# A change to a kernel

A Trainium2 kernel in raw Bass. Each change is traced through the code before it is run; then its result is given, and at the end why.

## The inputs

From the reference program:

~~~python
kernel_name = 'mk_dlrm_tower_d1_rec_r8_135d03'
~~~

The reference program's inputs, by name, type and shape:

~~~text
dense_ctx: float32 [1024, 16]
ids: int32 [1024, 50]
tbl_0: float32 [1000, 300]
tbl_1: float32 [12500, 300]
tbl_2: float32 [1000, 300]
tbl_3: float32 [1000, 300]
tbl_4: float32 [1250, 300]
tbl_5: float32 [12500, 300]
tbl_6: float32 [1250, 300]
tbl_7: float32 [1000, 300]
tbl_8: float32 [1250, 300]
tbl_9: float32 [12500, 300]
tbl_10: float32 [1000, 300]
tbl_11: float32 [12500, 300]
tbl_12: float32 [1250, 300]
tbl_13: float32 [1250, 300]
tbl_14: float32 [1250, 300]
tbl_15: float32 [1250, 300]
tbl_16: float32 [1000, 300]
tbl_17: float32 [1000, 300]
tbl_18: float32 [12500, 300]
tbl_19: float32 [1000, 300]
tbl_20: float32 [1000, 300]
tbl_21: float32 [1000, 300]
tbl_22: float32 [1250, 300]
tbl_23: float32 [1000, 300]
tbl_24: float32 [1000, 300]
tbl_25: float32 [1000, 300]
tbl_26: float32 [1250, 300]
tbl_27: float32 [1000, 300]
tbl_28: float32 [12500, 300]
tbl_29: float32 [1000, 300]
tbl_30: float32 [1000, 300]
tbl_31: float32 [1250, 300]
tbl_32: float32 [1000, 300]
tbl_33: float32 [1000, 300]
tbl_34: float32 [1000, 300]
tbl_35: float32 [1250, 300]
tbl_36: float32 [1250, 300]
tbl_37: float32 [1250, 300]
tbl_38: float32 [1000, 300]
tbl_39: float32 [1250, 300]
tbl_40: float32 [1000, 300]
tbl_41: float32 [1250, 300]
tbl_42: float32 [1250, 300]
tbl_43: float32 [1250, 300]
tbl_44: float32 [1000, 300]
tbl_45: float32 [1000, 300]
tbl_46: float32 [1250, 300]
tbl_47: float32 [1250, 300]
tbl_48: float32 [1250, 300]
tbl_49: float32 [1250, 300]
r_label_embedding: float32 [1024, 200, 300]
W_top1: float32 [216, 512]
b_top1: float32 [512]
W_top2: float32 [512, 256]
b_top2: float32 [256]
W_top3: float32 [256, 1]
L0_rec_w1: float32 [300, 8]
L0_rec_b1: float32 [8]
L0_rec_w2: float32 [8, 1]
L0_rec_w3: float32 [300, 8]
L0_rec_b3: float32 [8]
L0_rec_w4: float32 [8, 1]
L0_rec_w5: float32 [600, 300]
L0_rec_b5: float32 [300]
L0_rec_w6: float32 [300, 300]
L0_rec_b6: float32 [300]
L0_rec_w7: float32 [44850, 300]
L0_rec_b7: float32 [300]
L0_rec_w8: float32 [600, 300]
L0_rec_b8: float32 [300]
L0_rec_v: float32 [300, 4]
~~~

## The kernel

This version passes the check below. Parts that the changes do not touch are left out, as marked.

~~~python
from contextlib import ExitStack
import numpy as np
import concourse.bass as bass
from concourse import mybir
F32 = mybir.dt.float32
I32 = mybir.dt.int32
ALU = mybir.AluOpType
ACT = mybir.ActivationFunctionType
AX_X = mybir.AxisListType.X
P = 128
BATCH, FIELDS, EMB, LABELS, RANK, HIDDEN = 1024, 50, 300, 200, 4, 8
CTX, TOP1, TOP2 = 16, 512, 256
TILES = BATCH // P
PAD = float(-2 ** 32 + 1)
DISTANCES = EMB // 2
FINE = 5
# ... lines 17 to 21 left out
PHASE_ROWS = [P, P, COARSE * LEFT, 3 * THIRD]
UNITS = sum(n for _, n in PARTS)
CHUNKS = UNITS * FINE
STAGGER = PART_AT[3]
STARTS = [UNITS * (t // 2) + STAGGER * (t % 2) for t in range(TILES)]
# ... lines 27 to 32 stand in the diff
FG = 5
NFG = FIELDS // FG
HALF = 2 * FG
HALVES = NFG
SLAB = 8
SLABS = LABELS // SLAB
# ... lines 39 to 45 stand in the diff
QC, QCN = 120, 2 * EMB // 120
EC, ECN = 100, EMB // 100
ZW = LABELS + CTX
ZC, ZCN = ZW // 2, 2
M1, M2 = TOP1 // P, TOP2 // P
CONSTS, FOLD_CONSTS = 8, 6
FILLS = (FINE + 1) // 2
CHAIN = 8
# ... lines 54 to 64 stand in the diff
    return sum(u % UNITS >= at for at in PART_AT) - 1
def part_count(u):
    return u // UNITS * len(PARTS) + part_of(u)
def phase_of(u):
# ... lines 69 to 76 left out
def hh_at(t):
    return t % 2 * 2 + t // 2 % 2
def gathers(t):
    return 16 * FG * (t // 2 + 1)
def wsums_before(t):
    return sum(DVE0) + (t - 1) * 2 * FIELDS if t else 0
# ... lines 83 to 88 stand in the diff
    dots = [("dots", t, h) for t in range(1, TILES) for h in range(HALVES)]
    rest = [item for t in range(1, TILES) for item in
            [("mask", t, 0), ("normalise", t, 0)] + [("wsums", t, h) for h in range(HALVES)] + [("pooled", t, 0)]]
    slabs = [("slab", t, s) for t in range(TILES) for s in range(SLABS)]
    now = c = abs_tick = normalise_at = 0
    mask_at = {}
# ... lines 95 to 101 stand in the diff
        if switch is not None and n >= switch:
            if n < switch + X_SLOTS:
                return weighed[TILES - 1, HALVES - 1]
# ... lines 105 to 110 stand in the diff
            held = bool(rest) and c > STARTS[rest[0][1]] - 8
            if now >= due and not held:
                now = max(now, ended[c - RING]) + CROSS[len(active(c))]
                begun[c] = max(ended[c - 1], now + 15)
# ... lines 115 to 120 left out
        item, at = None, 1e9
        if rest:
            item, at = rest[0], 0
            kind, t, h = item
            if (kind == "mask" and u < mask_at.get(t, 1e9) or kind == "normalise" and u < normalise_at
                    or kind == "pooled" and t > 1 and u < STARTS[t - 1] - 4):
                at = due
# ... lines 128 to 131 left out
        slab, slab_at = None, 1e9
# ... lines 133 to 184 left out
BEFORE, ITEMS, TAIL, POOL_TICKS, LOADS, SWITCH = plan()
LABELLED = {item[1]: u for u in range(TOTAL) for item in ITEMS[u] if item[::2] == ("slab", SLABS - 1)}
BY_POOL = [(TILES - 1) * SLABS + s for s in range(1, SLABS, 3)]
# ... lines 188 to 190 left out
ROWS_BEFORE, _rows = {}, JUNK
for _item in [("dots", 0, h) for h in range(HALVES)] + BEFORE + [i for u in ITEMS for i in u] + TAIL:
    ROWS_BEFORE[_item] = _rows
# ... lines 194 to 197 left out
    turn, slot = divmod(n - SWITCH + SLOTS, END_SLOTS)
    return slot, turn + (SWITCH // SLOTS if slot < SLOTS else 1)
def schedule():
    at = {}
# ... lines 202 to 213 left out
    late = []
    tops = ("zt", "h1", "h2", "y")
    for t in range(TILES):
        tick = (LABELLED.get(t, TOTAL) + 1) * FINE + 2
        taken = sorted(at)
        while any(tick - 4 < k < tick + 19 for k in taken):
            tick += 1
        if tick + 16 > TOTAL * FINE:
            late.append(t)
# ... lines 223 to 229 stand in the diff
            copies.setdefault(tick - 2, []).append(("f7s", of, 0))
        if name == "fill" and phase_of(of)[0] >= 2:
            copies.setdefault(tick - 2, []).append(("dup", of, n))
# ... lines 233 to 235 left out
def dlrm_tower(nc, ids, tables, labels, ctx_in, w_score, b_rep, w5, w6, b7_in, w7, w8a_in, w8b,
               v_i, v_j, top1, bias1, top2, bias2, top3, ident_in, y_out):
    with ExitStack() as ctx:
        def sb(name, shape, dt=F32):
            return ctx.enter_context(nc.sbuf_tensor(name, shape, dt))
        def ps(name, shape):
            return ctx.enter_context(nc.psum_tensor(name, shape, F32))
        def sem(name):
            return ctx.enter_context(nc.semaphore(name))
        ident = sb("ident", [P, P])
        w5_sb = sb("w5_sb", [QC + 1, QCN, EMB])
        w68 = sb("w68", [EC + 1, ECN, EMB])
        w8_sb = sb("w8_sb", [EC + 1, ECN, EMB])
        top1_sb = sb("top1_sb", [ZC, ZCN, TOP1])
        bias1_sb = sb("bias1_sb", [P, M1])
        top2_sb = sb("top2_sb", [P, M1, TOP2])
        bias2_sb = sb("bias2_sb", [P, M2])
# ... lines 253 to 255 left out
        score_u = sb("score_u", [P, 2, EMB + 1])
# ... lines 257 to 261 left out
        top, ntop, exsum, rsum, top_a, exsum_a, factor = (columns[:, i, :] for i in range(7))
        score = sb("score", [P, 2, 2, FIELDS])
        empty = sb("empty", [P, FIELDS], I32)
        ex = sb("ex", [P, 2, FIELDS])
        qa = sb("qa", [P, 2, 2, EMB])
        q = sb("q", [P, 2 * EMB])
# ... lines 268 to 274 stand in the diff
        big = sb("big", [P, 2 * ECN * P])
        small = sb("small", [P, EMB])
        qt = big[:, 0:QCN * P]
        f7t, ht = (big[:, n * ECN * P:(n + 1) * ECN * P] for n in range(2))
        ones = big[96:P, (QCN - 1) * P:2 * ECN * P]
        h1t = big[:, 0:M1 * P]
        f7s = small[:, 0:EMB]
        zt = small[0:ZC, 0:ZCN * P]
        h2t = small[:, 0:M2 * P]
# ... lines 284 to 287 left out
        at = [0]
# ... lines 289 to 293 left out
        score_w = early(HIDDEN, 2, EMB + 1)
        score_v = early(HIDDEN, 2, P)
        w6t = early(EC, ECN, EMB + 1)
        w8a = early(EC, ECN, EMB)
        b7 = early(EC + 1, ECN, EC + 1)
# ... lines 299 to 307 stand in the diff
        ident_loaded = sem("ident_loaded")
        consts = sem("consts")
        filled = sem("filled")
        g_ready = sem("g_ready")
        ids_loaded = sem("ids_loaded")
        first_ids = sem("first_ids")
        gathered = [[sem(f"gathered{parity}_{j}") for j in range(NFG)] for parity in range(2)]
        abs_done = sem("abs_done")
        rows_done = sem("rows_done")
        exp1_done = sem("exp1_done")
        chain = sem("chain")
        ntop_ready = sem("ntop_ready")
        exp2_done = sem("exp2_done")
        wsum_done = sem("wsum_done")
        diag_ready = sem("diag_ready")
        diag_used = sem("diag_used")
        first_sums = sem("first_sums")
        factor_ready = sem("factor_ready")
        q_ready = sem("q_ready")
        cross_ready = sem("cross_ready")
        w7_loaded = [sem(f"w7_loaded{i}") for i in range(W7_RING)]
        picked_ready = sem("picked_ready")
        coarse_ready = sem("coarse_ready")
        fine_ready = sem("fine_ready")
        chunk_ready = sem("chunk_ready")
        unit_used = sem("unit_used")
        pe_step = sem("pe_step")
        copied = sem("copied")
        out8_ready = sem("out8_ready")
        slab_loaded = [sem(f"slab_loaded{i}") for i in range(END_SLOTS)]
# ... lines 338 to 344 stand in the diff
        def row_of(t, n):
            return lab[:, n, :] if t == 1 and n < LAB_FIELDS else x[:, n, :]
        def slab_place(slot):
            if slot < SLOTS:
                return lab[:, slot * SLAB:(slot + 1) * SLAB, :]
            return x[:, (slot - SLOTS) * SLAB:(slot - SLOTS + 1) * SLAB, :]
        def hh_cols(u, start, *tail):
            tiles = active(u)
            cols = hh[:, bass.ds(hh_at(tiles[0]), 1), bass.ds(start, 1)]
            step = hh_at(tiles[-1]) - hh_at(tiles[0])
            return bass.AP(tensor=cols.tensor, offset=cols.offset,
                           ap=[list(cols.ap[0]), [max(step, 1) * HH, len(tiles)]]
                           + [list(dim) for dim in tail])
# ... lines 358 to 363 stand in the diff
            def copy(self, name, u, n):
                if name == "fill":
                    self.fine += 1
                elif name == "out8":
                    self.out8 += 1
# ... lines 369 to 375 stand in the diff
        def _(sp):
            sp.dma_start(ids_sb[:, 0, :], ids[0:P, :]).then_inc(first_ids, 16)
            sp.dma_start(score_w, w_score).then_inc(score_consts, 16)
            sp.dma_start(score_v, b_rep).then_inc(score_consts, 16)
            sp.dma_start(v_rows[:, 0, :], v_i).then_inc(g_consts, 16)
            sp.dma_start(v_rows[:, 1, :], v_j).then_inc(g_consts, 16)
            sp.dma_start(ident[:], ident_in).then_inc(ident_loaded, 16)
            last = ECN - 1
            for dst, src in ((w6t, w6), (w8a, w8a_in), (w8_sb[0:EC], w8b[0:EC]), (b7[0:EC], b7_in[0:EC]),
                             (w8_sb[EC:EC + 1, last, :], w8b[EC:EC + 1, last, :]),
                             (b7[EC:EC + 1, last, :], b7_in[EC:EC + 1, last, :])):
                sp.dma_start(dst, src).then_inc(fold_consts, 16)
            last = QCN - 1
            for dst, src in ((w5_sb[0:QC], w5[0:QC]), (w5_sb[QC:QC + 1, last, :], w5[QC:QC + 1, last, :]),
                             (top1_sb[:], top1), (top2_sb[:], top2), (bias1_sb[:], bias1),
                             (bias2_sb[:], bias2), (top3_sb[:], top3), (z[:, :, LABELS:ZW], ctx_in)):
                sp.dma_start(dst, src).then_inc(consts, 16)
            for kind, n in LOADS:
                if kind == "w7":
                    if n >= W7_RING:
                        sp.wait_ge(unit_used, n - W7_RING + 1)
                    sp.dma_start(w7_sb[:, n % W7_RING, :], w7[n % UNITS]).then_inc(w7_loaded[n % W7_RING], 16)
# ... lines 398 to 400 left out
                if n < SLOTS:
                    sp.wait_ge(wsum_done, wsums_before(1) + 2 * SLAB * (n + 1))
                elif SWITCH <= n < SWITCH + X_SLOTS:
                    sp.wait_ge(wsum_done, wsums_before(TILES))
                else:
                    held = n - SLOTS if n < SWITCH else n - END_SLOTS
                    if held in BY_POOL:
                        sp.wait_ge(sums_done, SLAB * (BY_POOL.index(held) + 1))
                    else:
                        sp.wait_ge(rows_done, ROWS_BEFORE["slab", held // SLABS, held % SLABS] + SLAB)
                sp.dma_start(slab_place(slot).rearrange("p k e -> p (k e)"),
                             label_rows[t, :, s * SLAB * EMB:(s + 1) * SLAB * EMB]
                             ).then_inc(slab_loaded[slot], 16)
        @block.gpsimd
        def _(pool):
# ... lines 416 to 418 left out
            def gather(t, n):
# ... lines 420 to 422 left out
                ).then_inc(gathered[t % 2][n // FG], 16)
# ... lines 424 to 426 left out
            pool.wait_ge(copied, ECN + 1)
            for n in range(LAB_FIELDS):
                gather(1, n)
            pool.wait_ge(wsum_done, sum(DVE0))
# ... lines 431 to 436 stand in the diff
                        pool.wait_ge(wsum_done, wsums_before(t - 1) + 2 * FG * (n // FG + 1))
                    gather(t, n)
            for t in (TILES - 2, TILES - 1):
                for j in range(NFG):
                    pool.wait_ge(gathered[t % 2][j], gathers(t))
            pool.wait_ge(out8_ready, TILES)
            row8 = out8[:, (TILES - 1) % OUT8, :]
            row8 = bass.AP(tensor=row8.tensor, offset=row8.offset,
                           ap=[list(row8.ap[0]), [0, SLAB], [1, EMB]])
            for n in BY_POOL:
                slot, loads = slab_slot(n)
                pool.wait_ge(slab_loaded[slot], 16 * loads)
                pool.tensor_tensor(slab_place(slot), slab_place(slot), row8, ALU.mult).then_inc(multiplied, 1)
        @block.vector
        def _(dve):
            dve.memset(ones, 1.0).then_inc(filled, 1)
            dve.memset(pads[:], PAD).then_inc(filled, 1)
            for r in range(JUNK):
                dve.memset(junk[:, r, :], 0.0).then_inc(rows_done, 1)
            dve.wait_ge(filled, 2)
            dve.wait_ge(copied, 1)
            def make_g():
                dve.wait_ge(g_consts, 32)
                dve.tensor_tensor(v_rows[:, 0, :], v_rows[:, 0, :], v_rows[:, 1, :],
                                  ALU.mult).then_inc(g_ready, 1)
                dve.wait_ge(g_ready, 1)
                dve.tensor_reduce(g_all[:], v_rows[:, 0, :].rearrange("p (n r) -> p n r", r=RANK),
                                  AX_X, ALU.add).then_inc(g_ready, 1)
            def row(count, in0, in1, out):
                dve.wait_ge(rows_done, count - JUNK + 1)
                dve.scalar_tensor_tensor(junk[:, count % JUNK, :], in0, 1.0, in1, ALU.mult, ALU.mult,
                                         accum_out=out).then_inc(rows_done, 1)
# ... lines 469 to 476 left out
            def mask(t):
                dve.wait_ge(abs_done, FIELDS * (t + 1))
# ... lines 479 to 487 left out
                dve.tensor_scalar(ntop, top, -1.0, None, ALU.mult).then_inc(ntop_ready, 1)
            def normalise(t):
# ... lines 490 to 492 left out
                for head in range(2):
                    dve.tensor_scalar(ex[:, head, :], ex[:, head, :], rsum[:, head:head + 1], None,
                                      ALU.mult).then_inc(chain, 1)
                then(t, 8)
            def weigh(t, k, n, head, part):
                if k < 4:
                    dve.tensor_scalar(part, row_of(t, n), ex[:, head, n:n + 1], None,
                                      ALU.mult).then_inc(wsum_done, 1)
                else:
                    dve.wait_ge(wsum_done, wsums_before(t) + k - 3)
                    dve.scalar_tensor_tensor(part, row_of(t, n), ex[:, head, n:n + 1], part,
                                             ALU.mult, ALU.add).then_inc(wsum_done, 1)
# ... lines 505 to 507 left out
            def pooled(t):
                dve.wait_ge(wsum_done, wsums_before(t + 1))
                dve.wait_ge(pe_step, Q_TURNED[t - 1])
                dve.tensor_tensor(q[:].rearrange("p (h e) -> p h e", h=2), qa[:, 0], qa[:, 1],
                                  ALU.add).then_inc(q_ready, 1)
                dve.wait_ge(q_ready, t + 1)
            def first_top(group, top, before):
                fields = GROUPS[group]
                lo, hi = fields[0], fields[-1] + 1
                dve.wait_ge(abs_done, hi)
# ... lines 518 to 520 left out
                dve.wait_ge(chain, before + 1)
# ... lines 522 to 524 left out
                dve.wait_ge(chain, before + 3)
                dve.tensor_reduce(top, score[:, 0, :, lo:hi], AX_X, ALU.max).then_inc(chain, 1)
                dve.wait_ge(chain, before + 4)
            def first_group():
                dve.memset(columns[:, 2:4, :], 0.0).then_inc(chain, 1)
                first_top(0, top_a, 1)
                dve.tensor_scalar(ntop, top_a, -1.0, None, ALU.mult).then_inc(ntop_ready, 1)
            def weigh_first(i):
# ... lines 533 to 536 left out
                if i < 4:
                    dve.tensor_scalar(part, x[:, n, :], ex[:, head, n:n + 1], None,
                                      ALU.mult).then_inc(wsum_done, 1)
                else:
                    dve.wait_ge(wsum_done, i - 3)
                    dve.scalar_tensor_tensor(part, x[:, n, :], ex[:, head, n:n + 1], part,
                                             ALU.mult, ALU.add).then_inc(wsum_done, 1)
            def second_group():
                first_top(1, top, 5)
                dve.tensor_tensor(top, top, top_a, ALU.max).then_inc(chain, 1)
                dve.wait_ge(chain, 10)
                dve.wait_ge(exp2_done, 2)
# ... lines 549 to 557 stand in the diff
                dve.wait_ge(chain, 11)
                dve.tensor_tensor(rsum, rsum, exsum, ALU.add).then_inc(chain, 1)
                dve.wait_ge(chain, 12)
                dve.reciprocal(rsum, rsum).then_inc(chain, 1)
                dve.wait_ge(chain, 13)
                for head in range(2):
                    dve.tensor_scalar(ex[:, head, NA:FIELDS], ex[:, head, NA:FIELDS], rsum[:, head:head + 1],
# ... lines 565 to 571 stand in the diff
                                      ALU.mult).then_inc(first_sums, 1)
                for i in range(DVE0[1]):
                    n, head = BY_DVE[1][i // 2], i % 2
                    part = sums[1 - i // 2 % 2][:, head, :]
                    if i < 2:
                        dve.tensor_scalar(part, x[:, n, :], ex[:, head, n:n + 1], None,
# ... lines 578 to 593 stand in the diff
                    dve.wait_ge(fine_ready, FILLS * (part_count(u) + 1))
                dve.wait_ge(coarse_ready, u + 1)
                if u >= RING:
# ... lines 597 to 603 stand in the diff
                                  fine[0:rows, part_count(u) % PLACES, :, slot * P:(slot + n) * P],
# ... lines 605 to 617 stand in the diff
                    row(ROWS_BEFORE["slab", t, s] + k, slab_place(slot)[:, k, :], row8,
                        z[:, t, s * SLAB + k:s * SLAB + k + 1])
            def take(items):
                for kind, t, n in items:
# ... lines 622 to 648 left out
        @block.tensor
        def _(pe):
            steps = Steps()
# ... lines 652 to 657 stand in the diff
                    pe.wait_ge(fine_ready, steps.fine)
                if steps.out8:
# ... lines 660 to 671 stand in the diff
                rows = PHASE_ROWS[phase]
                for m in range(2 * n, min(2 * n + 2, FINE)):
                    for t in active(u):
                        dst = misc[0:rows, (m % 2 * 2 + t % 2) * P:(m % 2 * 2 + t % 2 + 1) * P]
                        if phase < 2:
                            start = (EMB, P)[phase] - m
                            last = pe.transpose(dst, hh[:, hh_at(t), start:start + P], ident[:])
                        else:
                            last = pe.transpose(dst, dup[:, m % 2, t % 2, 0:rows], ident[:])
# ... lines 681 to 683 left out
            def turn_q(t):
                pe.wait_ge(q_ready, t + 1)
                for c in range(QCN):
                    dst = scratch(t)[0:QC, c * P:(c + 1) * P] if c < 4 else misc[0:QC, 0:P]
                    last = pe.transpose(dst, q[:, c * QC:(c + 1) * QC], ident[:])
                done(last)
            def make_h(t):
                dst = scratch(t)[:, 0:EMB]
                for c in range(QCN):
                    rows = QC + (c == QCN - 1)
                    last = pe.matmul(dst, qt[0:rows, c * P:(c + 1) * P], w5_sb[0:rows, c, :],
                                     start=c == 0, stop=c == QCN - 1)
                done(last)
            def turn_f7(t):
                for c in range(ECN):
                    pe.transpose(scratch(t)[0:EC, c * P:(c + 1) * P], f7s[:, c * EC:(c + 1) * EC], ident[:])
                for c in range(ECN):
                    last = pe.transpose(misc[0:EC, c * P:(c + 1) * P],
                                        hh[:, hh_at(t), c * EC:(c + 1) * EC], ident[:])
                done(last)
            def make_out8(t):
                dst = scratch(t)[:, 0:EMB]
                for c in range(ECN):
                    pe.matmul(dst, f7t[0:EC, c * P:(c + 1) * P], w8_sb[0:EC, c, :], start=c == 0, stop=False)
                for c in range(ECN):
                    rows = EC + (c == ECN - 1)
# ... lines 710 to 716 stand in the diff
                for c in range(ZCN):
                    last = pe.transpose(misc[0:ZC, c * P:(c + 1) * P], z[:, t, c * ZC:(c + 1) * ZC], ident[:])
                done(last)
            def make_h1(bank):
                for m in range(M1):
                    for c in range(ZCN):
                        last = pe.matmul(acc[:, bank, m * P:(m + 1) * P], top1_sb[:, c, m * P:(m + 1) * P],
                                         zt[:, c * P:(c + 1) * P], start=c == 0, stop=c == ZCN - 1)
                done(last)
            def make_h2():
                for m in range(M2):
                    for c in range(M1):
                        last = pe.matmul(misc[:, m * P:(m + 1) * P], top2_sb[:, c, m * P:(m + 1) * P],
                                         h1t[:, c * P:(c + 1) * P], start=c == 0, stop=c == M1 - 1)
                done(last)
            def make_y():
                for c in range(M2):
                    last = pe.matmul(misc[0:1, 0:P], top3_sb[:, c:c + 1], h2t[:, c * P:(c + 1) * P],
# ... lines 735 to 745 stand in the diff
                    turn_q(of)
                elif name == "h":
                    make_h(of)
                elif name == "f7t":
                    turn_f7(of)
                elif name == "out8":
# ... lines 752 to 757 stand in the diff
                    make_h2()
                elif name == "y":
                    make_y()
# ... lines 761 to 767 stand in the diff
            pe.wait_ge(filled, 2)
            for m in range(ECN):
                cols = EC + (m == ECN - 1)
                for c in range(ECN):
                    last = pe.matmul(acc[0:cols, m, 0:EMB], w6t[:, c, m * EC:m * EC + cols], w8a[:, c, :],
                                     start=c == 0, stop=m < ECN - 1 and c == ECN - 1)
            for c in range(ECN):
                rows = EC + (c == ECN - 1)
                last = pe.matmul(acc[0:EC + 1, ECN - 1, 0:EMB], b7[0:rows, c, :], w8_sb[0:rows, c, :],
# ... lines 777 to 779 left out
            pe.wait_ge(copied, steps.copied)
            for group, sums in enumerate((acc[:, 1:3], coarse)):
                for i in range(PE0[group]):
                    n, head = BY_PE[group][i // 2], i % 2
                    k = sum(PE0[:group]) + i
                    pe.wait_ge(diag_ready, k + 1)
                    pe.matmul(sums[:, head, 0:EMB], diag[:, k % DIAGS, :], x[:, n, :],
# ... lines 787 to 795 stand in the diff
                pe.wait_ge(w7_loaded[u % W7_RING], 16 * (u // W7_RING + 1))
                for m in range(FINE):
                    pe.wait_ge(chunk_ready, u * FINE + m + 1)
                    for t in tiles:
                        last = pe.matmul(acc[:, t % 3, 0:EMB],
                                         prod[0:rows, u % RING, m, t % 2 * P:(t % 2 + 1) * P],
                                         w7_sb[0:rows, u % W7_RING, m * EMB:(m + 1) * EMB],
                                         start=u == STARTS[t] and m == 0,
# ... lines 804 to 811 stand in the diff
            for name, of, n in END_BURSTS:
                burst(name, of, n, TILES % 3)
        @block.scalar
        def _(act):
            steps = Steps()
            def turned():
                steps.pe += 1
                act.wait_ge(pe_step, steps.pe)
            def copy(out, in_, func=ACT.Copy, **kw):
                act.activation(out, in_, func, **kw).then_inc(copied, 1)
# ... lines 822 to 836 stand in the diff
                slot, tiles = slots_of(u)
                start, width = ((2 * P + THIRD, LEFT), (2 * P, THIRD))[phase - 2]
                times = PHASE_ROWS[phase] // width
                for m in range(2 * n, min(2 * n + 2, FINE)):
# ... lines 841 to 843 left out
            def copy_fine(u, n):
                rows = rows_of(u)
                slot, tiles = slots_of(u)
                ms = range(2 * n, min(2 * n + 2, FINE))
                made = misc[0:rows, 0:len(ms) * 2 * P].rearrange("p (m b) -> p m b", b=2 * P)
                act.activation(fine[0:rows, part_count(u) % PLACES, ms[0]:ms[-1] + 1,
                                    slot * P:(slot + tiles) * P],
# ... lines 851 to 856 stand in the diff
                elif name == "dup":
                    repeat_fine(of, n)
                else:
                    turned()
# ... lines 861 to 865 left out
                elif name == "h":
                    copy(hh[:, hh_at(of), 0:EMB], acc[:, of % 3, 0:EMB])
                    copy(hh[:, hh_at(of), EMB:HH], acc[:, of % 3, 0:HH - EMB])
                    act.wait_ge(copied, made + 2)
                elif name == "f7t":
                    copy(f7t[0:EC, :], acc[0:EC, of % 3, 0:ECN * P])
                    copy(ht[0:EC, :], misc[0:EC, 0:ECN * P])
                elif name == "out8":
                    if of >= OUT8:
# ... lines 875 to 880 stand in the diff
                    for m in range(M1):
                        copy(h1t[:, m * P:(m + 1) * P], acc[:, bank, m * P:(m + 1) * P], ACT.Relu,
                             bias=bias1_sb[:, m:m + 1])
                elif name == "h2":
                    for m in range(M2):
                        copy(h2t[:, m * P:(m + 1) * P], misc[:, m * P:(m + 1) * P], ACT.Relu,
                             bias=bias2_sb[:, m:m + 1])
                elif name == "y":
                    if of:
                        act.wait_ge(y_stored, 16 * of)
                    copy(y_sb[:], misc[0:1, 0:P])
                    act.wait_ge(copied, made + 1)
                    act.dma_start(y_out[of * P:(of + 1) * P, :].rearrange("b o -> o b"),
                                  y_sb[:]).then_inc(y_stored, 16)
# ... lines 895 to 903 stand in the diff
                slot, _ = slab_slot(BY_POOL[n])
                for k in range(SLAB):
                    column = BY_POOL[n] % SLABS * SLAB + k
                    product = slab_place(slot)[:, k, :]
                    act.activation(product, product, ACT.Copy,
                                   accum_out=z[:, TILES - 1, column:column + 1]).then_inc(sums_done, 1)
            def exp_scores(t, fields=range(FIELDS)):
                act.wait_ge(rows_done, ROWS_BEFORE["dots", t, fields[-1] // FG] + HALF)
                for head in range(2):
                    scores = score[:, t % 2, head, fields[0]:fields[-1] + 1]
                    act.activation(scores, scores, ACT.Exp,
                                   bias=score_u[:, head, EMB:EMB + 1]).then_inc(exp1_done, 1)
# ... lines 916 to 921 left out
            def exp_first(group):
                act.wait_ge(ntop_ready, group + 1)
                lo, hi = GROUPS[group][0], GROUPS[group][-1] + 1
                if group:
                    act.activation(factor[:, 0:1], top_a[:, 0:1], ACT.Exp, bias=ntop[:, 0:1]).then_inc(
                        factor_ready, 1)
                    act.activation(factor[:, 1:2], top_a[:, 1:2], ACT.Exp, bias=ntop[:, 1:2]).then_inc(
                        factor_ready, 1)
                for head in range(2):
                    act.activation(ex[:, head, lo:hi], score[:, 0, head, lo:hi], ACT.Exp,
                                   bias=ntop[:, head:head + 1],
                                   accum_out=(exsum if group else exsum_a)[:, head:head + 1]
                                   ).then_inc(exp2_done, 1)
            def make_diags(group, some):
                for i in some:
                    n, head = BY_PE[group][i // 2], i % 2
                    k = sum(PE0[:group]) + i
                    if k >= DIAGS:
                        act.wait_ge(diag_used, k - DIAGS + 1)
# ... lines 941 to 947 stand in the diff
                    sum_abs(0, n)
            for j in range(3):
                abs_group(j)
            turned()
# ... lines 952 to 955 left out
            act.wait_ge(copied, steps.copied)
            for j in range(3, NA // FG):
                abs_group(j)
            exp_scores(0, GROUPS[0])
# ... lines 960 to 972 stand in the diff
                sum_abs(1, n)
            for name, of, n in HEAD_BURSTS:
                respond(name, of, n, 0)
                if name == "qt":
# ... lines 977 to 983 stand in the diff
            for u in range(TOTAL):
                rows = rows_of(u)
                slot, n = slots_of(u)
                act.wait_ge(cross_ready, u + 1)
                for m in range(FINE):
                    chunk = prod[0:rows, u % RING, m, slot * P:(slot + n) * P]
# ... lines 990 to 997 stand in the diff
                    for name, t, i in POOL_TICKS.get(tick, ()):
                        if name == "abs":
                            sum_abs(t, i)
                        elif name == "exp_scores":
# ... lines 1002 to 1010 left out
            act.wait_ge(y_stored, 16 * TILES)
# ... lines 1012 to 1027 left out
    row_of = lo * EMB - lo * (lo + 1) // 2 - lo - 1 + hi
# ... lines 1029 to 1080 left out
~~~

## The check

Each version is built for the chip and then run in the instruction-level simulator with its race detector on. The run must end, and the outputs must be finite and agree with the reference within bounds. A version can fail by a data race, a semaphore race, a deadlock, NaN or inf, wrong values, a read of memory that it has not written, or a refusal by the build. The simulator fills memory that was never written with NaN and refuses most reads of bytes that still belong to an earlier tile.

## Change 1, to the kernel above

~~~diff
--- before.py
+++ after.py
@@ -27,6 +27,7 @@
 ENDS = [at + UNITS for at in STARTS]
 TOTAL = ENDS[-1]
 RING = 3
+PICKED, COARSE_RING, AHEAD = 4, 3, 3
 W7_RING = 4
 PLACES = 3
 HH = 448
@@ -39,7 +40,7 @@
 SLOTS = 3
 X_SLOTS = FIELDS // SLAB
 END_SLOTS = X_SLOTS + SLOTS
-OUT8 = 3
+OUT8 = 2
 DIAGS = 5
 JUNK = 4
 LAB_FIELDS = SLOTS * SLAB
@@ -54,11 +55,12 @@
 HEAD_ABS = 2 * FG
 NA = 30
 GROUPS = [range(NA), range(NA, FIELDS)]
-BY_DVE = [range(22, NA), range(40, FIELDS)]
-BY_PE = [range(22), range(NA, 40)]
+BY_DVE = [range(22, NA), range(38, FIELDS)]
+BY_PE = [range(22), range(NA, 38)]
 DVE0 = [2 * len(fields) for fields in BY_DVE]
 PE0 = [2 * len(fields) for fields in BY_PE]
 CHAIN0 = 16
+LAST_OUT8 = (TILES - 2) % 3
 def active(u):
     return sorted((t for t in range(TILES) if STARTS[t] <= u < ENDS[t]), key=lambda t: t % 2)
 def part_of(u):
@@ -83,6 +85,7 @@
 COST = {"dots": 40, "wsums": 45, "slab": 32, "mask": 15, "normalise": 8, "pooled": 9}
 CROSS, UNIT, GATHER, LOAD_W7, LOAD_SLAB = (0, 8, 14), (0, 29, 57), 70, 20, 33
 FIRST_CROSS, GATHERED, FIRST_GATHER, PACE = 45, -230, 63, 75
+SECOND_GATHER = 20
 def plan():
     before, items, tail = [], [[] for _ in range(TOTAL)], []
     pool_ticks, loads = {}, [(0, "w7", u) for u in range(W7_RING)]
@@ -95,7 +98,7 @@
     begun, ended = {}, {-1: FIRST_CROSS, -2: 0, -3: 0}
     landed, weighed, slab_end, slab_ready, switch = {}, {}, [], {}, None
     gather_end = GATHERED
-    for t, j in [(1, j) for j in range(NFG)] + [(2, j) for j in range(LAB_FIELDS // FG)]:
+    for t, j in [(1, j) for j in range(NFG)]:
         gather_end += FIRST_GATHER
         landed[t, j] = gather_end + 20
     def slot_free(n):
@@ -105,6 +108,10 @@
             return slab_end[n - END_SLOTS]
         return slab_end[n - SLOTS] if n >= SLOTS else weighed.get((1, HALVES - 1), 1e9)
     while c < TOTAL or len(slab_end) < len(slabs):
+        if c == SECOND_GATHER and (2, 0) not in landed:
+            for j in range(LAB_FIELDS // FG):
+                gather_end = max(gather_end, now) + GATHER
+                landed[2, j] = gather_end + 25
         u, nslab, due, held = c - 1, len(slab_end), 1e9, False
         if c < TOTAL:
             due = FIRST_CROSS if c < 2 else begun[c - 2] + 0.45 * UNIT[len(active(c - 2))]
@@ -223,7 +230,12 @@
             continue
         for n, name in enumerate(tops):
             at[tick + 4 * n] = (name, t, 0)
-    end = [("f7t", TILES - 1, 0), ("out8", TILES - 1, 0)] + [(name, t, 0) for t in late for name in tops]
+    at[TOTAL * FINE - 9] = ("last_h", TILES - 1, 0)
+    at[TOTAL * FINE - 5] = ("last_f6", TILES - 1, 0)
+    end = [("last_f7", TILES - 1, 0), ("last_out8", TILES - 1, 0)]
+    end += [(name, t, 0) for t in late[:-1] for name in tops]
+    end += [(name, TILES - 1, 0) for name in ("zt", "last_h1", "last_h2", "y")]
+    assert late[-1] == TILES - 1
     copies = {}
     for tick, (name, of, n) in sorted(at.items()):
         if name == "f7t":
@@ -268,7 +280,7 @@
         hh = sb("hh", [P, 4, HH])
         fine = sb("fine", [P, PLACES, FINE, 2 * P])
         dup = sb("dup", [P, 2, 2, P])
-        picked = sb("picked", [P, RING, 2, P])
+        picked = sb("picked", [P, PICKED, 2, P])
         prod = sb("prod", [P, RING, FINE, 2 * P])
         w7_sb = sb("w7_sb", [P, W7_RING, FINE * EMB])
         out8 = sb("out8", [P, OUT8, EMB])
@@ -299,9 +311,9 @@
         junk = sb("junk", [P, JUNK, EMB])
         z = sb("z", [P, TILES, ZW])
         acc = ps("acc", [P, 3, 512])
-        coarse = ps("coarse", [P, 2, 512])
+        coarse = ps("coarse", [P, COARSE_RING, 512])
         misc = ps("misc", [P, 512])
-        heads = ps("heads", [P, 2, 512])
+        abs_junk = ps("abs_junk", [P, 512])
         score_consts = sem("score_consts")
         fold_consts = sem("fold_consts")
         g_consts = sem("g_consts")
@@ -338,7 +350,6 @@
         y_stored = sem("y_stored")
         multiplied = sem("multiplied")
         sums_done = sem("sums_done")
-        copy_ready = sem("copy_ready")
         v_rows = prod[:].rearrange("p r m b -> p (r m b)")[:, 0:2 * CHUNKS * RANK].rearrange(
             "p (two n) -> p two n", two=2)
         label_rows = labels.rearrange("(t p) k e -> t p (k e)", p=P)
@@ -358,6 +369,7 @@
         HEAD_BURSTS = [("qt", 0, 0), ("h", 0, 0)] + [("fill", 0, n) for n in range(FILLS)]
         steps_in_order = HEAD_BURSTS + [BURSTS[tick] for tick in sorted(BURSTS)] + END_BURSTS
         Q_TURNED = {t: 3 + steps_in_order.index(("qt", t, 0)) for t in range(TILES)}
+        LAST_OUT8_MADE = 3 + steps_in_order.index(("last_out8", TILES - 1, 0))
         class Steps:
             def __init__(self):
                 self.pe = self.copied = self.fine = self.out8 = 0
@@ -369,7 +381,8 @@
                 elif name == "dup":
                     self.copied += len(range(2 * n, min(2 * n + 2, FINE)))
                 else:
-                    self.copied += {"f7s": 1, "qt": 2, "h": 2, "f7t": 2, "zt": 1, "h1": M1, "h2": M2,
+                    self.copied += {"last_h": 1, "last_f6": 0, "last_f7": 1, "last_out8": 0, "last_h1": M1, "last_h2": M2,
+                                    "f7s": 1, "qt": 2, "h": 2, "f7t": 2, "zt": 1, "h1": M1, "h2": M2,
                                     "y": 1}[name]
         block = ctx.enter_context(nc.Block())
         @block.sync
@@ -431,6 +444,7 @@
             pool.wait_ge(diag_used, sum(PE0))
             for n in range(LAB_FIELDS, FIELDS):
                 gather(1, n)
+            pool.wait_ge(unit_used, SECOND_GATHER)
             for t in range(2, TILES):
                 for n in range(FIELDS):
                     if t > 2 and n % FG == 0 or t == 2 and n >= LAB_FIELDS and (n == LAB_FIELDS or n % FG == 0):
@@ -549,9 +563,6 @@
                 dve.tensor_scalar(ntop, top, -1.0, None, ALU.mult).then_inc(ntop_ready, 1)
                 dve.wait_ge(wsum_done, DVE0[0])
                 dve.tensor_tensor(qa[:, 0], qa[:, 0], qa[:, 1], ALU.add).then_inc(first_sums, 1)
-                dve.wait_ge(first_sums, 1)
-                dve.wait_ge(diag_used, PE0[0])
-                dve.tensor_tensor(qa[:, 0], qa[:, 0], acc[:, 1:3, 0:EMB], ALU.add).then_inc(first_sums, 1)
                 dve.wait_ge(exp2_done, 4)
                 dve.wait_ge(factor_ready, 2)
                 dve.tensor_tensor(rsum, exsum_a, factor, ALU.mult).then_inc(chain, 1)
@@ -565,7 +576,7 @@
                                       None, ALU.mult).then_inc(chain, 1)
                 dve.tensor_tensor(factor, factor, rsum, ALU.mult).then_inc(chain, 1)
                 dve.wait_ge(chain, 16)
-                dve.wait_ge(first_sums, 2)
+                dve.wait_ge(first_sums, 1)
                 sums = [qa[:, 1], q[:].rearrange("p (h e) -> p h e", h=2)]
                 for head in range(2):
                     dve.tensor_scalar(sums[0][:, head, :], qa[:, 0, head, :], factor[:, head:head + 1], None,
@@ -578,16 +589,22 @@
                                           ALU.mult).then_inc(wsum_done, 1)
                         continue
                     if i < 4:
-                        dve.wait_ge(first_sums, 3 + head)
+                        dve.wait_ge(first_sums, 2 + head)
                     else:
                         dve.wait_ge(wsum_done, DVE0[0] + i - 3)
                     dve.scalar_tensor_tensor(part, x[:, n, :], ex[:, head, n:n + 1], part,
                                              ALU.mult, ALU.add).then_inc(wsum_done, 1)
                 dve.wait_ge(wsum_done, sum(DVE0))
+                dve.wait_ge(diag_used, PE0[0])
+                for head in range(2):
+                    dve.scalar_tensor_tensor(sums[0][:, head, :], acc[:, 1 + head, 0:EMB],
+                                             factor[:, head:head + 1], sums[0][:, head, :],
+                                             ALU.mult, ALU.add).then_inc(first_sums, 1)
+                dve.wait_ge(first_sums, 5)
                 dve.tensor_tensor(qa[:, 0], sums[0], sums[1], ALU.add).then_inc(first_sums, 1)
-                dve.wait_ge(first_sums, 5)
+                dve.wait_ge(first_sums, 6)
                 dve.wait_ge(diag_used, sum(PE0))
-                dve.tensor_tensor(sums[1], qa[:, 0], coarse[:, :, 0:EMB], ALU.add).then_inc(q_ready, 1)
+                dve.tensor_tensor(sums[1], qa[:, 0], coarse[:, 0:2, 0:EMB], ALU.add).then_inc(q_ready, 1)
                 dve.wait_ge(q_ready, 1)
             def cross(u):
                 if begins_part(u):
@@ -597,7 +614,7 @@
                     dve.wait_ge(unit_used, u - RING + 1)
                 rows = rows_of(u)
                 slot, n = slots_of(u)
-                window = coarse[0:rows, u % 2, slot * P:(slot + n) * P]
+                window = coarse[0:rows, u % COARSE_RING, slot * P:(slot + n) * P]
                 window = bass.AP(tensor=window.tensor, offset=window.offset,
                                  ap=[list(window.ap[0]), [0, FINE], [1, n * P]])
                 dve.tensor_tensor(prod[0:rows, u % RING, :, slot * P:(slot + n) * P],
@@ -605,13 +622,12 @@
                                   window, ALU.mult).then_inc(cross_ready, 1)
             def slab(t, s):
                 row8 = out8[:, t % OUT8, :]
-                if s == 0:
+                if t == TILES - 1:
+                    row8 = acc[:, LAST_OUT8, 0:EMB]
+                    if s == 0:
+                        dve.wait_ge(pe_step, LAST_OUT8_MADE)
+                elif s == 0:
                     dve.wait_ge(out8_ready, t + 1)
-                if t == TILES - 1:
-                    if s == 0:
-                        dve.tensor_copy(heads[:, 0, 0:EMB], row8).then_inc(copy_ready, 1)
-                        dve.wait_ge(copy_ready, 1)
-                    row8 = heads[:, 0, 0:EMB]
                 slot, loads = slab_slot(t * SLABS + s)
                 dve.wait_ge(slab_loaded[slot], 16 * loads)
                 for k in range(SLAB):
@@ -652,6 +668,9 @@
             def done(ins):
                 ins.then_inc(pe_step, 1)
                 steps.pe += 1
+            def keep_busy(bank, count):
+                for _ in range(count):
+                    pe.matmul(acc[:, bank, 0:EMB], ident[:], w7_sb[:, 0, 0:EMB], start=True, stop=True)
             def after_copies():
                 pe.wait_ge(copied, steps.copied)
                 if steps.fine:
@@ -660,12 +679,12 @@
                     pe.wait_ge(out8_ready, steps.out8)
             def turn_coarse(u):
                 pe.wait_ge(picked_ready, u + 1)
-                if u >= 2:
-                    pe.wait_ge(cross_ready, u - 1)
+                if u >= COARSE_RING:
+                    pe.wait_ge(cross_ready, u - COARSE_RING + 1)
                 rows = rows_of(u)
                 for t in active(u):
-                    last = pe.transpose(coarse[0:rows, u % 2, t % 2 * P:(t % 2 + 1) * P],
-                                        picked[:, u % RING, t % 2, 0:rows], ident[:])
+                    last = pe.transpose(coarse[0:rows, u % COARSE_RING, t % 2 * P:(t % 2 + 1) * P],
+                                        picked[:, u % PICKED, t % 2, 0:rows], ident[:])
                 last.then_inc(coarse_ready, 1)
             def turn_fine(u, n):
                 phase, _ = phase_of(u)
@@ -710,7 +729,43 @@
                     last = pe.matmul(dst, ht[0:rows, c * P:(c + 1) * P], w68[0:rows, c, :],
                                      start=False, stop=c == ECN - 1)
                 done(last)
+            def turn_h(t):
+                for c in range(ECN):
+                    last = pe.transpose(misc[0:EC, c * P:(c + 1) * P],
+                                        hh[:, hh_at(t), c * EC:(c + 1) * EC], ident[:])
+                done(last)
+            def make_last_f6(t):
+                for c in range(ECN):
+                    rows = EC + (c == ECN - 1)
+                    last = pe.matmul(acc[:, LAST_OUT8, 0:EMB], ht[0:rows, c * P:(c + 1) * P], w68[0:rows, c, :],
+                                     start=c == 0, stop=False)
+                done(last)
+            def turn_last_f7():
+                for c in range(ECN):
+                    last = pe.transpose(misc[0:EC, c * P:(c + 1) * P], f7s[:, c * EC:(c + 1) * EC], ident[:])
+                done(last)
+            def make_last_out8():
+                for c in range(ECN):
+                    last = pe.matmul(acc[:, LAST_OUT8, 0:EMB], f7t[0:EC, c * P:(c + 1) * P], w8_sb[0:EC, c, :],
+                                     start=False, stop=c == ECN - 1)
+                done(last)
+            def make_last_h1():
+                for m in range(M1):
+                    for c in range(ZCN):
+                        last = pe.matmul(acc[:, TILES % 3, m * P:(m + 1) * P], top1_sb[:, c, m * P:(m + 1) * P],
+                                         zt[:, c * P:(c + 1) * P], start=c == 0, stop=c == ZCN - 1)
+                    done(last)
+            def make_last_h2(before):
+                for c in range(M1):
+                    pe.wait_ge(copied, before + c + 1)
+                    for m, dst in enumerate((misc, acc[:, LAST_OUT8, :])):
+                        last = pe.matmul(dst[:, 0:P], top2_sb[:, c, m * P:(m + 1) * P], h1t[:, c * P:(c + 1) * P],
+                                         start=c == 0, stop=c == M1 - 1)
+                done(last)
             def turn_z(t):
+                if t == TILES - 1:
+                    pe.wait_ge(rows_done, ROWS_BEFORE["slab", t, SLABS - 1] - 2 * SLAB)
+                    keep_busy((TILES - 1) % 3, 8)
                 pe.wait_ge(rows_done, ROWS_BEFORE["slab", t, SLABS - 1] + SLAB)
                 if t == TILES - 1:
                     pe.wait_ge(sums_done, SLAB * len(BY_POOL))
@@ -735,11 +790,14 @@
                                      start=c == 0, stop=c == M2 - 1)
                 done(last)
             def burst(name, of, n, bank):
-                if name == "f7t":
+                if name in ("f7t", "last_f7"):
                     steps.copy("f7s", of, n)
                 if name == "fill" and phase_of(of)[0] >= 2:
                     steps.copy("dup", of, n)
-                after_copies()
+                if name == "last_h2":
+                    make_last_h2(steps.copied - M1)
+                else:
+                    after_copies()
                 if name == "fill":
                     turn_fine(of, n)
                 elif name == "qt":
@@ -752,6 +810,16 @@
                     make_out8(of)
                 elif name == "zt":
                     turn_z(of)
+                elif name == "last_h":
+                    turn_h(of)
+                elif name == "last_f6":
+                    make_last_f6(of)
+                elif name == "last_f7":
+                    turn_last_f7()
+                elif name == "last_out8":
+                    make_last_out8()
+                elif name == "last_h1":
+                    make_last_h1()
                 elif name == "h1":
                     make_h1(bank)
                 elif name == "h2":
@@ -761,7 +829,7 @@
                 steps.copy(name, of, n)
             pe.wait_ge(score_consts, 32)
             for head in range(2):
-                last = pe.matmul(heads[:, head, 0:EMB + 1], score_v[:, head, :], score_w[:, head, :],
+                last = pe.matmul(coarse[:, head, 0:EMB + 1], score_v[:, head, :], score_w[:, head, :],
                                  start=True, stop=True)
             done(last)
             pe.wait_ge(fold_consts, 16 * FOLD_CONSTS)
@@ -787,9 +855,11 @@
                               start=i < 2, stop=i >= PE0[group] - 2).then_inc(diag_used, 1)
             pe.wait_ge(ident_loaded, 16)
             pe.wait_ge(consts, 16 * CONSTS)
+            pe.wait_ge(w7_loaded[0], 16)
+            keep_busy(0, 8)
             for name, of, n in HEAD_BURSTS:
                 burst(name, of, n, 0)
-            for u in range(2):
+            for u in range(AHEAD):
                 turn_coarse(u)
             for u in range(TOTAL):
                 rows, tiles = rows_of(u), active(u)
@@ -804,8 +874,8 @@
                                          stop=u == ENDS[t] - 1 and m == FINE - 1)
                     if m == FINE - 1:
                         last.then_inc(unit_used, 1)
-                    if m == 0 and u + 2 < TOTAL:
-                        turn_coarse(u + 2)
+                    if m == 0 and u + AHEAD < TOTAL:
+                        turn_coarse(u + AHEAD)
                     if u * FINE + m in BURSTS:
                         name, of, n = BURSTS[u * FINE + m]
                         burst(name, of, n, (max(t for t in range(TILES) if STARTS[t] <= u) + 1) % 3)
@@ -822,15 +892,15 @@
             def pick_window(u):
                 phase, k = phase_of(u)
                 slot, n = slots_of(u)
-                out = picked[:, u % RING, slot:slot + n, :]
+                out = picked[:, u % PICKED, slot:slot + n, :]
                 if phase < 2:
                     cols = hh_cols(u, P * phase + FINE * k + 1, [1, P])
                 else:
                     start, windows, width = ((2 * P + THIRD, COARSE, LEFT), (2 * P, 3, THIRD))[phase - 2]
                     cols = hh_cols(u, start + windows * FINE * k + 1, [FINE, windows], [1, width])
                     out = out[:, :, 0:windows * width].rearrange("p t (k n) -> p t k n", k=windows)
-                if u >= RING:
-                    act.wait_ge(coarse_ready, u - RING + 1)
+                if u >= PICKED:
+                    act.wait_ge(coarse_ready, u - PICKED + 1)
                 act.activation(out, cols, ACT.Copy).then_inc(picked_ready, 1)
             def repeat_fine(u, n):
                 phase, _ = phase_of(u)
@@ -851,6 +921,14 @@
                                made[:, :, slot * P:(slot + tiles) * P], ACT.Copy).then_inc(fine_ready, 1)
             def respond(name, of, n, bank):
                 made = steps.copied
+                if name == "last_f6":
+                    return turned()
+                if name == "last_h1":
+                    for m in range(M1):
+                        turned()
+                        copy(h1t[:, m * P:(m + 1) * P], acc[:, TILES % 3, m * P:(m + 1) * P], ACT.Relu,
+                             bias=bias1_sb[:, m:m + 1])
+                    return steps.copy(name, of, n)
                 if name == "f7s":
                     act.wait_ge(unit_used, ENDS[of])
                     copy(f7s, acc[:, of % 3, 0:EMB])
@@ -875,6 +953,16 @@
                         act.wait_ge(rows_done, ROWS_BEFORE["slab", of - OUT8, SLABS - 1] + SLAB)
                     act.activation(out8[:, of % OUT8, :], acc[:, of % 3, 0:EMB],
                                    ACT.Copy).then_inc(out8_ready, 1)
+                elif name == "last_h":
+                    copy(ht[0:EC, :], misc[0:EC, 0:ECN * P])
+                elif name == "last_f7":
+                    copy(f7t[0:EC, :], misc[0:EC, 0:ECN * P])
+                elif name == "last_out8":
+                    act.wait_ge(rows_done, ROWS_BEFORE["slab", of - OUT8, SLABS - 1] + SLAB)
+                    act.activation(out8[:, of % OUT8, :], acc[:, LAST_OUT8, 0:EMB], ACT.Copy).then_inc(out8_ready, 1)
+                elif name == "last_h2":
+                    for m, made_at in enumerate((misc, acc[:, LAST_OUT8, :])):
+                        copy(h2t[:, m * P:(m + 1) * P], made_at[:, 0:P], ACT.Relu, bias=bias2_sb[:, m:m + 1])
                 elif name == "zt":
                     copy(zt, misc[0:ZC, 0:ZCN * P])
                 elif name == "h1":
@@ -895,9 +983,9 @@
                 steps.copy(name, of, n)
             def sum_abs(t, n):
                 act.wait_ge(gathered[t % 2][n // FG], gathers(t))
-                if FIELDS * t + n >= 2:
-                    act.wait_ge(abs_done, FIELDS * t + n - 1)
-                act.activation(heads[:, n % 2, 0:EMB], row_of(t, n), ACT.Abs,
+                if FIELDS * t + n >= 1:
+                    act.wait_ge(abs_done, FIELDS * t + n)
+                act.activation(abs_junk[:, 0:EMB], row_of(t, n), ACT.Abs,
                                accum_out=absum[:, t % 2, n:n + 1]).then_inc(abs_done, 1)
             def sum_rows(n):
                 act.wait_ge(multiplied, n + 1)
@@ -941,7 +1029,7 @@
                     act.activation(diag[:, k % DIAGS, :], ident[:], ACT.Copy,
                                    scale=ex[:, head, n:n + 1]).then_inc(diag_ready, 1)
             turned()
-            copy(score_u[:], heads[:, :, 0:EMB + 1])
+            copy(score_u[:], coarse[:, 0:2, 0:EMB + 1])
             act.wait_ge(copied, 1)
             def abs_group(j):
                 for n in range(j * FG, (j + 1) * FG):
@@ -960,13 +1048,14 @@
             exp_first(0)
             act.wait_ge(ident_loaded, 16)
             act.wait_ge(exp2_done, 2)
-            late = range(NA // FG, NFG)
-            for i, j in enumerate(late):
-                make_diags(0, range(PE0[0] * i // (len(late) + 1), PE0[0] * (i + 1) // (len(late) + 1)))
+            for j, some in zip(range(NA // FG, NFG), ((0, 11), (11, 21), (21, 31), (31, 34))):
+                make_diags(0, range(*some))
                 abs_group(j)
-            make_diags(0, range(PE0[0] * len(late) // (len(late) + 1), PE0[0]))
+            make_diags(0, range(34, 38))
             exp_scores(0, GROUPS[1])
+            make_diags(0, range(38, 40))
             exp_first(1)
+            make_diags(0, range(40, PE0[0]))
             act.wait_ge(chain, 16)
             make_diags(1, range(PE0[1]))
             for n in range(HEAD_ABS // 2):
@@ -977,7 +1066,7 @@
                     for n in range(HEAD_ABS // 2, HEAD_ABS):
                         sum_abs(1, n)
                 if name == "h":
-                    for u in range(RING):
+                    for u in range(PICKED):
                         pick_window(u)
             act.wait_ge(g_ready, 2)
             act.wait_ge(consts, 16 * CONSTS)
@@ -990,8 +1079,8 @@
                     pair = u % UNITS * FINE + m
                     act.activation(chunk, chunk, ACT.Copy,
                                    scale=g_all[0:rows, pair:pair + 1]).then_inc(chunk_ready, 1)
-                    if m == 1 and u + RING < TOTAL:
-                        pick_window(u + RING)
+                    if m == 1 and u + PICKED < TOTAL:
+                        pick_window(u + PICKED)
                     tick = u * FINE + m
                     for name, of, i in COPIES.get(tick, ()):
                         respond(name, of, i, (max(t for t in range(TILES) if STARTS[t] <= u) + 1) % 3)
~~~

### Trace

1. Hunks in order.
- Constants: PICKED=4, COARSE_RING=3, AHEAD=3, OUT8 3→2, BY_DVE[1]=38..49, BY_PE[1]=30..37, LAST_OUT8=6%3=0, SECOND_GATHER=20. DVE0=[16,24], PE0=[44,16].
- plan(): tile 2's first landings leave the initial list; a block at c==20 sets them if (2, 0) is not in landed.
- schedule(): new bursts last_h, last_f6 at ticks TOTAL*FINE-9 and -5; end list last_f7, last_out8, ..., zt, last_h1, last_h2, y.
- picked gets 4 slots, coarse 3 banks; heads becomes abs_junk; copy_ready goes; LAST_OUT8_MADE; Steps.copy counts.
- Pool waits unit_used>=20 before tile 2's gathers.
- second_group: the acc[:,1:3] add moves later; first_sums renumbered. cross uses u%3. slab of tile 7 reads acc bank 0.
- PE: keep_busy, turn_coarse ring, six new burst functions, score matmuls into coarse, AHEAD.
- ACT: pick ring, new responses, sum_abs into one bank, diag order.

2. Space. PSUM: acc 3 + coarse 3 + misc 1 + abs_junk 1 = 8 banks, exactly the count the Trainium skill, "PSUM — Partial Sum Buffer", gives. SBUF: picked +1024 B, out8 −1200 B per partition; the total shrinks.

3. Score matmuls into coarse banks 0, 1. ACT's `copy(score_u[:], coarse[:, 0:2, ...])` follows `turned()`. PE's group 1 writes coarse[:, head] with head 0, 1 after `pe.wait_ge(copied, steps.copied)` and `diag_ready`; ACT passed `act.wait_ge(copied, 1)` before any diag. Ordered.

4. first_sums. Increments: qa add →1; two factor scalings →2, 3; waits `2 + head` at i=2, 3 give 2 and 3, matching. Two new scalar_tensor_tensor →4, 5, after wsum_done>=40 and diag_used>=44; wait 5; add →6; wait 6. Each new op has one PSUM tensor input. The result is factor·(DVE part + PE part), the same sum as before. Head PE bursts that reuse acc start from `q_ready`, raised after these reads. keep_busy(0, 8) writes bank 0 only; the folded weights there were copied before `pe.wait_ge(copied, steps.copied)`, and w7_sb slot 0 is covered by `w7_loaded[0]`. scratch(t) is left out; either way later matmuls follow in program order.

5. Diag order. Ranges 0-11, 11-21, 21-31, 31-34, 34-38, 38-40, 40-44 cover k=0..43 in order. Group 0 diags read ex fields 0..21; exp_first(1) writes ex 30..49 and DVE scales NA:FIELDS. Can diag k=40..43 stall? They need diag_used>=36..39, which PE supplies from diag_ready alone. exp_first(1) precedes them, so DVE's exp2_done>=4 arrives. DVE's diag_used>=44 comes after chain 16, no cycle.

6. Coarse and picked rings. turn_coarse(u) writes bank u%3: u=3 waits cross_ready>=1, cross(0) having read bank 0; u=10 waits 8, cross(7) read bank 1. PE issues turn_coarse(u+3) at unit u, m=0, needing cross_ready>=u+1, already implied by chunk_ready. It needs picked_ready>=u+4; pick(u+3) is issued by ACT at unit u−1, m=1, needing coarse_ready>=u, given at unit u−4. pick(4) overwrites slot 0 after coarse_ready>=1. Banks 0, 1 are first rewritten after the qt burst's q_ready. Does the earlier pick find hh of a new tile written? The "h" tick is set in lines 202 to 213, left out.

7. sum_abs. The k-th call waits abs_done>=k, so the previous write of abs_junk has completed; k=0 has no predecessor. fp32 PSUM write by ACT is legal.

8. Pool wait unit_used>=20. Tile 2's dots need the gathers; plan no longer sets landed[2, j] at the start, and sets it at c==20 only if (2, 0) is not in landed by then. unit_used>=20 needs cross(19), which DVE issues before those dots. The use of landed is left out.

9. Step counts. PE's pe_step: last_h1 raises it four times, ACT calls turned() four times; last_f6 calls turned() once with no copy, count 0 on both sides. last_out8 comes before last_h1, so LAST_OUT8_MADE=3+index holds. The Steps.copy "out8" branch is not taken for last_out8; copied +0, and ACT raises out8_ready to 8 for Pool. copies: "f7s" is registered only for name=="f7t" in `at`; the tile-7 f7s response lies in lines 1002 to 1010, left out, while PE counts it for last_f7. If that end loop keyed on "f7t" the counts would split; the printed lines do not show it.

10. Bank 0 at the end. Tile 6 accumulates in 6%3=0 and ends STAGGER units before TOTAL; last_f6 at TOTAL*FINE−5 runs after_copies, waiting out8_ready>=steps.out8, so tile 6's out8 copy has read bank 0, given its burst tick is earlier. Are ticks −9 and −5 free? `tick + 16 > TOTAL * FINE` lets tops reach TOTAL*FINE−4, so an overwrite or a use of bank (7+1)%3=2 and misc is possible in principle; real ticks depend on left-out lines. Between last_f6 (start) and last_out8 (start=False) only banks 1 and misc are written, so the bits survive. ht row 100 comes from `ones`, big[96:128, 512:768]; ht chunk 2 is columns 640..768. h1t covers 0..512 only; qt copies use rows 0..119 in column 512..640 and f7t/ht copies rows 0..99. A late qt would overwrite ht, but tile 7's qt long precedes.

11. Two readers of bank 0. After pe_step reaches LAST_OUT8_MADE, ACT in "last_out8" passes `turned()` and `act.wait_ge(rows_done, ROWS_BEFORE["slab", 5, 24] + SLAB)`, long met, then reads `acc[:, LAST_OUT8, 0:EMB]`. DVE in slab(7, 0) passes `dve.wait_ge(pe_step, LAST_OUT8_MADE)` and reads `row8 = acc[:, LAST_OUT8, 0:EMB]` in row(). Is there a wait between them? `out8_ready` is waited only under `elif s == 0`, which tile 7 no longer reaches; its heads copy and copy_ready went too. The remaining waits are slab_loaded (DMA, gated on earlier slabs or wsum_done) and rows_done (DVE's own). ACT waits on no tile-7 row. Both engines are released by one increment onto one bank, all quadrants. The Trainium skill, "PSUM — Partial Sum Buffer", states that a ScalarE read with a VectorE read on one bank × quadrant raises PSUM_COLLISION, reads against reads included. Nothing printed orders them.

12. Remaining places. keep_busy(1, 8) writes bank 1, whose f7s copy is covered by after_copies. make_last_h2 writes bank 0 after turn_z waited for all tile-7 rows and sums_done, which follows out8_ready through Pool; misc is free once copied>=before+1 covers the zt copy. Per-chunk waits before+c+1 match h1t chunks. With OUT8=2, out8 slot reuse waits for slab t−2's rows; tile 7 uses slot 1, matching Pool's 7%2.

13. Weighing. Counts, rings, space and values hold on the printed lines. The one open place is step 11: two engines reading bank 0 unordered on every schedule. On the chip this is a bank conflict. Whether the race detector reports a read against a read, the Trainium skill does not say; the check names bank conflicts among races. The deadlock risks of steps 8 and 9 rest on unseen lines and rank lower. The forecast is a data race at acc bank 0 between the last_out8 copy and slab(7, 0).

Verdict before the run: it fails with a data race (chance of passing: 42 in 100).

### Result

The version failed with a data race.

~~~text
PsumBankConflict: PSUM bank conflict (core 0): DVE READ(acc) and the earlier Activation READ(acc) both use PSUM bank 0, partitions 0-31, and nothing orders them: the earlier instruction is Activation instruction #2677 and engine DVE is only synchronized with Activation instructions through #2676.
Prior Instruction I-21397 : ACT Activation wait:S[rows_done]>=2004 out=[dt.float32@out8_set+300:[[600, 128], [1, 300]]] in=[dt.float32@acc_set:[[1536, 128], [1, 300]], 0, 1, 0] func=ActivationFunctionType.Copy  update:S[out8_ready]++1
Current Instruction I-9735 : DVE TensorScalarPtr wait:S[rows_done]>=2201 out=[dt.float32@junk_set:[[1200, 128], [1, 300]], dt.float32@z_set+1512:[[1728, 128], [1, 1]]] in=[dt.float32@x_set+9600:[[15000, 128], [1, 300]], 1, dt.float32@acc_set:[[1536, 128], [1, 300]]] op0=AluOpType.mult reverse0=False op1=AluOpType.mult reverse1=False apply_transpose=False is_tensor_scalar_addr=False is_scalar_tensor_tensor=True is_tensor_tensor_scan=False negate_second_output=False  update:S[rows_done]++1
~~~

## Trying a fix

Step 11 found it: Activation #2677 is the `last_out8` copy, and the DVE read of `acc` is `slab(7, 0)`; DVE knows Activation only through #2676. DVE must await `out8_ready`. Likewise `last_h1` lets PE write bank 2 while ACT reads it; each `m` needs its own bank.

~~~diff
--- before.py
+++ after.py
@@ -371,4 +371,5 @@
         Q_TURNED = {t: 3 + steps_in_order.index(("qt", t, 0)) for t in range(TILES)}
         LAST_OUT8_MADE = 3 + steps_in_order.index(("last_out8", TILES - 1, 0))
+        LAST_H1 = [acc[:, TILES % 3, :]] + [coarse[:, i, :] for i in range(M1 - 1)]
         class Steps:
             def __init__(self):
@@ -627,4 +628,5 @@
                     if s == 0:
                         dve.wait_ge(pe_step, LAST_OUT8_MADE)
+                        dve.wait_ge(out8_ready, TILES)
                 elif s == 0:
                     dve.wait_ge(out8_ready, t + 1)
@@ -753,5 +755,5 @@
                 for m in range(M1):
                     for c in range(ZCN):
-                        last = pe.matmul(acc[:, TILES % 3, m * P:(m + 1) * P], top1_sb[:, c, m * P:(m + 1) * P],
+                        last = pe.matmul(LAST_H1[m][:, 0:P], top1_sb[:, c, m * P:(m + 1) * P],
                                          zt[:, c * P:(c + 1) * P], start=c == 0, stop=c == ZCN - 1)
                     done(last)
@@ -927,5 +929,5 @@
                     for m in range(M1):
                         turned()
-                        copy(h1t[:, m * P:(m + 1) * P], acc[:, TILES % 3, m * P:(m + 1) * P], ACT.Relu,
+                        copy(h1t[:, m * P:(m + 1) * P], LAST_H1[m][:, 0:P], ACT.Relu,
                              bias=bias1_sb[:, m:m + 1])
                     return steps.copy(name, of, n)
~~~

`out8_ready` reaches 8 only after ACT has read bank 0, and that copy needs only rows of tile 5, so no cycle arises. The four `last_h1` results use `acc` bank 2 and three `coarse` banks, whose last `cross` reads precede PE's last chunks. Counts and PSUM space stay unchanged. `last_h2` writes `misc` and bank 0, apart from those four. Faults resting on left-out lines remain the main risk. Chance of passing: 87 in 100.

The patched version passed the check.

The run confirms that the patched version passes the check; it was not run on a chip. The patch cures the fault by ordering VectorE's bank 0 reads after ScalarE's copy, and gives up the overlap of that copy with tile 7's label rows. The `LAST_OUT8_MADE` wait stays but is now redundant. The `LAST_H1` hunks were not run alone, so that second conflict is not proven by a run.

## Why change 1 failed

The rule is in the Trainium skill, "PSUM — Partial Sum Buffer": two engines may not access one bank × quadrant at once, reads against reads included. It covers a TensorE write beside a ScalarE read too, even at disjoint columns.

In the original kernel the `out8_ready` wait ran for every tile, and tile 7's rows read `heads`, not `acc`.

A chip would be harmed whenever the reads overlap: by that page, status 1004 and mostly wrong data (not run on a chip).

The trace in hindsight. Step 11 decided it, naming both readers and the skipped `out8_ready` wait.

Step 13 is false in "The one open place is step 11". There is a second: `make_last_h1` raises `pe_step` after each m and writes chunk m + 1 into bank 8 % 3 = 2 while ScalarE may read chunk m there, with no wait between; it is likely the next conflict, but no run showed it. The patched version gives each of the four chunks its own bank through `LAST_H1`. Step 13 is also false in "the check names bank conflicts among races": the check lists data races and semaphore races and does not mention bank conflicts.

The result settles step 13's doubt: the detector reports a read against a read. The patched version ran to the end and passed, so the deadlock doubts of steps 8 and 9 did not come true. Steps 6, 8, 9 and 10 rested on left-out lines.

To carry over. When a change makes a second engine read a PSUM bank directly instead of a copy, check that one of the two readers waits for the other's completion and that both do not wait only for the matmul, since ScalarE and VectorE reads of one bank × quadrant collide.
